# A change to a kernel

A Trainium2 kernel in Tile for eight cores. Each change is traced through the code before it is run; then its result is given, and at the end why.

## The reference

~~~python
import numpy as np
import jax
import jax.numpy as jnp
def _softmax(x, axis=-1):
    return jax.nn.softmax(x, axis=axis)
def _gelu(x):
    return jax.nn.gelu(x, approximate=True)
def _silu(x):
    return jax.nn.silu(x)
def _sigmoid(x):
    return jax.nn.sigmoid(x)
def _layernorm(x, axis=-1, eps=1e-5):
    m = jnp.mean(x, axis=axis, keepdims=True)
    v = jnp.var(x, axis=axis, keepdims=True)
    return (x - m) / jnp.sqrt(v + eps)
def _scatter_add(tgt, idx, src, axis=0):
    return tgt.at[idx].add(src)
def _segment_sum(src, seg, n):
    return jax.ops.segment_sum(src, seg, n)
kernel_name = 'mk_conv_preact_d1_conv_nchw128_13a5b9'
def setup_float32(seed: int = 0):
    np.random.seed(seed)
    _w = jnp.asarray
    def _rec_inputs():
        import jax
        import jax.numpy as jnp
        _gk = jax.random.key(0)
        x = -0.0003929 + 0.9999 * jax.random.normal(jax.random.fold_in(_gk, 1), (2, 128, 256, 256), jnp.float32)
        return x
    x = _rec_inputs()
    def _L0_conv_setup():
        import jax, jax.numpy as jnp
        import numpy as np
        H, N, LMAX, KCH = (128, 64, 256, 2)
        def _ssm_kernel(A_re, A_im, C_re, C_im, log_dt, L):
            A = A_re + 1j * A_im
            C = C_re + 1j * C_im
            dt = jnp.exp(log_dt)
            dtA = dt[:, None] * A
            K = C * (jnp.exp(dtA) - 1.0) / A
            vand = jnp.exp(dtA[:, :, None] * jnp.arange(L, dtype=dtA.real.dtype))
            return 2.0 * jnp.einsum('chn,hnl->chl', K, vand).real
        def _bidir_pad(k, L_in):
            k0, k1 = (k[:1], k[1:])
            fwd = jnp.pad(k0, ((0, 0), (0, 0), (0, L_in)))
            bwd = jnp.pad(k1[..., ::-1], ((0, 0), (0, 0), (L_in, 0)))
            return fwd + bwd
        key = jax.random.key(0)
        ks = jax.random.split(key, 8)
        B, L1, L2 = (2, 256, 256)
        u = jax.random.normal(ks[0], (B, H, L1, L2), jnp.float32)
        D = jax.random.normal(ks[1], (1, H), jnp.float32)
        def kparams(k_c, k_ci, k_dt):
            A_re = -0.5 * jnp.ones((H, N), jnp.float32)
            A_im = jnp.pi * jnp.broadcast_to(jnp.arange(N, dtype=jnp.float32), (H, N))
            C_re = jax.random.normal(k_c, (KCH, H, N), jnp.float32) * 0.5 ** 0.5
            C_im = jax.random.normal(k_ci, (KCH, H, N), jnp.float32) * 0.5 ** 0.5
            log_dt = jax.random.uniform(k_dt, (H,), jnp.float32, minval=np.log(0.001), maxval=np.log(0.1))
            return (A_re, A_im, C_re, C_im, log_dt)
        A_re0, A_im0, C_re0, C_im0, log_dt0 = kparams(ks[2], ks[3], ks[4])
        A_re1, A_im1, C_re1, C_im1, log_dt1 = kparams(ks[5], ks[6], ks[7])
        return {'u': u, 'D': D, 'A_re0': A_re0, 'A_im0': A_im0, 'C_re0': C_re0, 'C_im0': C_im0, 'log_dt0': log_dt0, 'A_re1': A_re1, 'A_im1': A_im1, 'C_re1': C_re1, 'C_im1': C_im1, 'log_dt1': log_dt1}
    _L0_conv_all = _L0_conv_setup()
    _L0_conv_in = {k: v for k, v in _L0_conv_all.items() if k in ('D', 'A_re0', 'A_im0', 'C_re0', 'C_im0', 'log_dt0', 'A_re1', 'A_im1', 'C_re1', 'C_im1', 'log_dt1', )}
    del _L0_conv_all
    return {
        "x": x,
        "L0_conv_D": _L0_conv_in["D"],
        "L0_conv_A_re0": _L0_conv_in["A_re0"],
        "L0_conv_A_im0": _L0_conv_in["A_im0"],
        "L0_conv_C_re0": _L0_conv_in["C_re0"],
        "L0_conv_C_im0": _L0_conv_in["C_im0"],
        "L0_conv_log_dt0": _L0_conv_in["log_dt0"],
        "L0_conv_A_re1": _L0_conv_in["A_re1"],
        "L0_conv_A_im1": _L0_conv_in["A_im1"],
        "L0_conv_C_re1": _L0_conv_in["C_re1"],
        "L0_conv_C_im1": _L0_conv_in["C_im1"],
        "L0_conv_log_dt1": _L0_conv_in["log_dt1"],
    }
def reference_float32(x, L0_conv_D, L0_conv_A_re0, L0_conv_A_im0, L0_conv_C_re0, L0_conv_C_im0, L0_conv_log_dt0, L0_conv_A_re1, L0_conv_A_im1, L0_conv_C_re1, L0_conv_C_im1, L0_conv_log_dt1):
    import jax
    import jax.numpy as jnp
    def _L0_conv_ref(u, D, A_re0, A_im0, C_re0, C_im0, log_dt0, A_re1, A_im1, C_re1, C_im1, log_dt1):
        import jax, jax.numpy as jnp
        import numpy as np
        H, N, LMAX, KCH = (128, 64, 256, 2)
        def _ssm_kernel(A_re, A_im, C_re, C_im, log_dt, L):
            A = A_re + 1j * A_im
            C = C_re + 1j * C_im
            dt = jnp.exp(log_dt)
            dtA = dt[:, None] * A
            K = C * (jnp.exp(dtA) - 1.0) / A
            vand = jnp.exp(dtA[:, :, None] * jnp.arange(L, dtype=dtA.real.dtype))
            return 2.0 * jnp.einsum('chn,hnl->chl', K, vand).real
        def _bidir_pad(k, L_in):
            k0, k1 = (k[:1], k[1:])
            fwd = jnp.pad(k0, ((0, 0), (0, 0), (0, L_in)))
            bwd = jnp.pad(k1[..., ::-1], ((0, 0), (0, 0), (L_in, 0)))
            return fwd + bwd
        B, _, L1, L2 = u.shape
        Lk1, Lk2 = (min(L1, LMAX), min(L2, LMAX))
        k1 = _bidir_pad(_ssm_kernel(A_re0, A_im0, C_re0, C_im0, log_dt0, Lk1), L1)
        k2 = _bidir_pad(_ssm_kernel(A_re1, A_im1, C_re1, C_im1, log_dt1, Lk2), L2)
        P1, P2 = (L1 + Lk1, L2 + Lk2)
        u_f = jnp.fft.rfftn(u, s=(P1, P2), axes=(-2, -1))
        kf1 = jnp.fft.fft(k1, n=P1, axis=-1)
        kf2 = jnp.fft.rfft(k2, n=P2, axis=-1)
        k_f = jnp.einsum('chm,chn->chmn', kf1, kf2)
        y_f = jnp.einsum('bhmn,chmn->bchmn', u_f, k_f)
        y = jnp.fft.irfftn(y_f, s=(P1, P2), axes=(-2, -1))[..., :L1, :L2]
        y = y + jnp.einsum('bhxy,ch->bchxy', u, D)
        return y.reshape(B, -1, L1, L2)
    def _gn(v, G=32, eps=1e-5):
        B_, C_, H_, W_ = v.shape
        g = v.reshape(B_, G, C_ // G, H_, W_)
        m = jnp.mean(g, axis=(2, 3, 4), keepdims=True)
        s = jnp.var(g, axis=(2, 3, 4), keepdims=True)
        return ((g - m) / jnp.sqrt(s + eps)).reshape(v.shape)
    def _ln_c(v, eps=1e-6):
        m = jnp.mean(v, axis=1, keepdims=True)
        s = jnp.var(v, axis=1, keepdims=True)
        return (v - m) / jnp.sqrt(s + eps)
    def _ln_t(v, eps=1e-5):
        m = jnp.mean(v, axis=-1, keepdims=True)
        s = jnp.var(v, axis=-1, keepdims=True)
        return (v - m) / jnp.sqrt(s + eps)
    def _to_tokens(v):
        B_, C_, H_, W_ = v.shape
        return v.reshape(B_, C_, H_ * W_).transpose(0, 2, 1)
    def _from_tokens(t, like):
        B_, C_, H_, W_ = like.shape
        return t.transpose(0, 2, 1).reshape(B_, C_, H_, W_)
    x = x + _L0_conv_ref(_gn(x), L0_conv_D, L0_conv_A_re0, L0_conv_A_im0, L0_conv_C_re0, L0_conv_C_im0, L0_conv_log_dt0, L0_conv_A_re1, L0_conv_A_im1, L0_conv_C_re1, L0_conv_C_im1, L0_conv_log_dt1)
    return x
_drawn_inputs = setup_float32
def setup_float32(seed=0):
    import zlib
    import numpy as np
    out = dict(_drawn_inputs(seed))
    spreads = {'L0_conv_A_re0': (-0.5, 0.2), 'L0_conv_A_re1': (-0.5, 0.2)}
    factors = {}
    for name, (base, spread) in spreads.items():
        noise = np.random.default_rng([zlib.crc32(name.encode()), seed]).standard_normal(out[name].shape)
        drawn = base * np.exp(spread * noise) if base else spread * noise
        out[name] = jnp.asarray(drawn.astype(out[name].dtype))
    for name, factor in factors.items():
        out[name] = (out[name] * factor).astype(out[name].dtype)
    return out
def setup_inputs():
    return {k: jnp.asarray(v).astype(jnp.bfloat16) for k, v in setup_float32(0).items()}
def reference(**inputs):
    out = reference_float32(**{k: v.astype(jnp.float32) for k, v in inputs.items()})
    return jax.tree.map(lambda v: v.astype(jnp.bfloat16), out)
~~~

## The kernel

This version passes the check below.

~~~python
import math
import concourse.bass as bass
from concourse import mybir
from concourse.kernels.custom_comms.operand import get_peer_info
from concourse.libnrt import PhysicalAddress, logical_to_physical_core_id
BF = mybir.dt.bfloat16
F32 = mybir.dt.float32
I32 = mybir.dt.int32
A = mybir.AluOpType
ACTF = mybir.ActivationFunctionType
MAGIC = float(1.5 * 2**23)
PI2 = 2.0 * math.pi
S = 3
NCH = 8
FIRST = (1, 1, 2)
def input_shard_spec():
    ch = ("core_a", "core_b", "hbm")
    spec = {"x": (None, ch, None, None), "L0_conv_D": (None, ch)}
    for k in "01":
        spec["L0_conv_A_re" + k] = (ch, None)
        spec["L0_conv_A_im" + k] = (ch, None)
        spec["L0_conv_C_re" + k] = (None, ch, None)
        spec["L0_conv_C_im" + k] = (None, ch, None)
        spec["L0_conv_log_dt" + k] = (ch,)
    return spec
def pieces(k):
    sizes = FIRST if k == 0 else (4,)
    lo = 0
    for n in sizes:
        yield lo, lo + n
        lo += n
def rev(ap, start, count):
    return bass.AP(ap.tensor, ap.offset + start * ap.ap[1][0], [list(ap.ap[0]), [-ap.ap[1][0], count]])
def bc(ap, dims):
    return bass.AP(ap.tensor, ap.offset, [list(ap.ap[0])] + [list(d) for d in dims])
def kernel(tc, ins, outs):
    nc = tc.nc
    out = outs[0]
    ins = {n: h[tuple(slice(None) for _ in h.shape)] for n, h in ins.items()}
    x = ins["x"]
    ov = out.rearrange("b c (p q) w -> p b c (q w)", p=128)
    xv = x.rearrange("b c (p q) w -> p b c (q w)", p=128)
    with (
        tc.sbuf_pool(name="const", bufs=1) as cp,
        tc.sbuf_pool(name="prep", bufs=1) as pp,
        tc.sbuf_pool(name="work", bufs=3) as wp,
        tc.tile_pool(name="scr", bufs=1, space=bass.MemoryType.DRAM) as dp,
        tc.psum_pool(name="psp", bufs=1) as psp,
        tc.psum_pool(name="pst", bufs=2) as pst,
        tc.psum_pool(name="psw", bufs=1) as psw,
        tc.psum_pool(name="psz", bufs=2) as psz,
        tc.psum_pool(name="psy", bufs=2) as psy,
    ):
        X = [cp.tile([128, 4, 512], BF, name=f"X{k}") for k in range(NCH)]
        O = [cp.tile([128, 4, 512], BF, name=f"O{k}") for k in range(NCH)]
        R = cp.tile([128, 7, S, 4, 512], BF, name="R")
        V_, S_, P_, G_ = nc.vector, nc.scalar, nc.tensor, nc.gpsimd
        nf = len(FIRST)
        shared = tc.collective(replica_groups=[list(range(8))], shared_outs=[R[:]], sems=7 * (S + nf - 1) + S)
        cc = shared.__enter__()
        order = tc.manual_schedule(
            engines={
                mybir.EngineType.PE,
                mybir.EngineType.DVE,
                mybir.EngineType.Activation,
                mybir.EngineType.SP,
                mybir.EngineType.Pool,
            }
        )
        order.__enter__()
        S_.preload_act_table(ACTF.Exp)
        idle = cp.tile([128, 256], BF, name="idle")
        V_.memset(idle[:], 0.0)
        ident = cp.tile([64, 64], BF, name="ident")
        V_.memset(ident[:], 0.0)
        li = cp.tile([128, 40], I32, name="li")
        spare = psw.tile([128, 256], F32, name="spare")
        def warm(n):
            for _ in range(n):
                P_.matmul(spare[:], idle[:, 0:128], idle[:], start=True, stop=True)
        pA = cp.tile([16, 2, 2, 64], BF, name="pA")
        pC = cp.tile([32, 2, 2, 64], BF, name="pC")
        ldt = cp.tile([128, 2, 16], BF, name="ldt")
        Db = cp.tile([128, 16], BF, name="Db")
        def load_x(k):
            g, b = k // 2, k % 2
            nc.sync.dma_start(out=X[k][:], in_=xv[:, b, 4 * g : 4 * g + 4])
        for k in range(2):
            nc.sync.dma_start(out=pA[:, 1, k], in_=ins[f"L0_conv_A_im{k}"])
            S_.dma_start(out=pA[:, 0, k], in_=ins[f"L0_conv_A_re{k}"])
            G_.dma_start(out=ldt[:, k], in_=ins[f"L0_conv_log_dt{k}"].partition_broadcast(128))
        for k in range(2):
            nc.sync.dma_start(out=pC[:, 1, k], in_=ins[f"L0_conv_C_im{k}"].rearrange("d h n -> (d h) n"))
            S_.dma_start(out=pC[:, 0, k], in_=ins[f"L0_conv_C_re{k}"].rearrange("d h n -> (d h) n"))
        G_.affine_select(
            out=ident[:], in_=ident[:], compare_op=A.not_equal, fill=1.0, base=0, pattern=[[-1, 64]], channel_multiplier=1
        )
        G_.iota(li[:, 0:8], pattern=[[32, 8]], base=0, channel_multiplier=0)
        G_.iota(li[:, 8:40], pattern=[[1, 32]], base=0, channel_multiplier=0)
        G_.dma_start(out=Db[:], in_=ins["L0_conv_D"].rearrange("o h -> (o h)").partition_broadcast(128))
        for k in range(5):
            load_x(k)
        warm(14)
        power = cp.tile([128, 1], F32, name="power")
        V_.memset(power[:], -0.5)
        L = cp.tile([128, 40], F32, name="L")
        phi = cp.tile([128, 5], F32, name="phi")
        for half, vals in enumerate(((0.25, 0.5, 0.25, 0.25, 0.0), (0.5, -0.25, 0.0, 0.25, 0.0))):
            for j, v in enumerate(vals):
                V_.memset(phi[64 * half : 64 * half + 64, j : j + 1], v)
        ones = cp.tile([128, 128], F32, name="ones")
        V_.memset(ones[:], 1.0 / (128.0 * 2048.0))
        column = cp.tile([128, 1], BF, name="column")
        V_.memset(column[:], 1.0)
        V_.tensor_copy(L[:], li[:])
        PTA = pst.tile([128, 2, 4, 2, 4], F32, name="PTA", tag="tb")
        PTC = pst.tile([128, 4, 4, 2, 4], F32, name="PTC", tag="tb")
        halves = [slice(0, 64), slice(64, 128)]
        for rows in halves:
            for j in range(2):
                for k in range(2):
                    P_.matmul(PTA[rows, j, :, k, :], pA[:, j, k], ident[0:16, 0:16], start=True, stop=True)
        for rows in halves:
            for j in range(2):
                for k in range(2):
                    P_.matmul(PTC[rows, 2 * j : 2 * j + 2, :, k, :], pC[:, j, k], ident[0:32, 0:32], start=True, stop=True)
        warm(7)
        dt = cp.tile([128, 32], F32, name="dt")
        S_.activation(
            dt[:].rearrange("p (g k h) -> p k g h", g=4, k=2), ldt[:].rearrange("p k (g h) -> p k g h", g=4), ACTF.Exp
        )
        PA = cp.tile([128, 2, 32], F32, name="PA")
        PC = cp.tile([128, 4, 32], F32, name="PC")
        ar = cp.tile([128, 32], F32, name="ar")
        at = cp.tile([128, 32], F32, name="at")
        V_.tensor_copy(PA[:], PTA[:].rearrange("p j g k h -> p j (g k h)"))
        V_.tensor_tensor(ar[:], PA[:, 0], dt[:], A.mult)
        XE = [pp.tile([128, 8, 40], F32, name=f"xe{g}") for g in range(4)]
        SB = [pp.tile([128, 144 if g == 0 else 128], F32, name=f"sb{g}") for g in range(4)]
        SV = [pp.tile([128, 8, 32], F32, name=f"sv{g}") for g in range(4)]
        E1 = cp.tile([128, 32], F32, name="E1")
        S_.activation(E1[:], ar[:], ACTF.Exp)
        def amplitudes(g, engine):
            xl = XE[g]
            engine.tensor_tensor(xl[:], bc(ar[:, 8 * g :], [[1, 8], [0, 40]]), bc(L[:], [[0, 8], [1, 40]]), A.mult)
            S_.activation(xl[:], xl[:], ACTF.Exp)
        def phases(g):
            e8 = at[:, 8 * g :]
            n = 144 if g == 0 else 128
            ya = pp.tile([128, 8, 8], F32, name=f"ya{g}", tag="ya", bufs=2)
            ta = pp.tile([128, 144], F32, name=f"ta{g}", tag="ta", bufs=2)
            yb = pp.tile([128, 8, 32], F32, name=f"yb{g}", tag="yb", bufs=2)
            tv = yb[:].rearrange("p e b -> p (e b)")
            ra = pp.tile([128, 144], F32, name=f"ra{g}", tag="ra")
            rv = pp.tile([128, 256], F32, name=f"rv{g}", tag="rv")
            V_.tensor_tensor(ya[:], bc(e8, [[1, 8], [0, 8]]), bc(L[:], [[0, 8], [1, 8]]), A.mult)
            V_.tensor_tensor(yb[:], bc(e8, [[1, 8], [0, 32]]), bc(L[:, 8:40], [[0, 8], [1, 32]]), A.mult)
            V_.tensor_tensor(
                ta[:, 0:128].rearrange("p (v e a) -> p v e a", v=2, e=8),
                bc(ya[:], [[0, 2], [8, 8], [1, 8]]),
                bc(phi[:], [[1, 2], [0, 8], [0, 8]]),
                A.add,
            )
            if g == 0:
                one_step(ta[:, 128:144], 0, 8)
            V_.tensor_scalar(tv, tv, phi[:, 2:3], None, A.add)
            V_.tensor_scalar(ra[:, 0:n], ta[:, 0:n], MAGIC, MAGIC, A.add, A.subtract)
            V_.tensor_scalar(rv[:], tv, MAGIC, MAGIC, A.add, A.subtract)
            V_.tensor_tensor(ra[:, 0:n], ta[:, 0:n], ra[:, 0:n], A.subtract)
            if g == 0:
                V_.reciprocal(inv[:, :, 0:8], inv[:, :, 0:8])
            V_.tensor_tensor(rv[:], tv, rv[:], A.subtract)
            S_.activation(SB[g][:], ra[:, 0:n], ACTF.Sin, scale=PI2)
            S_.activation(SV[g][:].rearrange("p e b -> p (e b)"), rv[:], ACTF.Sin, scale=PI2)
        def one_step(dst, lo, n):
            V_.tensor_tensor(
                dst.rearrange("p (v e) -> p v e", v=2),
                bc(at[:, lo:], [[0, 2], [1, n]]),
                bc(phi[:, 3:5], [[1, 2], [0, n]]),
                A.add,
            )
        V_.scalar_tensor_tensor(at[:], PA[:, 1], 1.0 / PI2, dt[:], A.mult, A.mult)
        amplitudes(0, G_)
        S_.preload_act_table(ACTF.Sin)
        def small(name, n=1):
            return cp.tile([128, n, 32], F32, name=name)
        sq, inv, wv, q1, q2, Gv = small("sq", 2), small("inv"), small("wv", 2), small("q1", 4), small("q2", 4), small("Gv", 4)
        ec, h1, h2 = small("ec", 2), small("h1", 4), small("h2", 4)
        K = small("K", 4)
        G_.tensor_tensor(sq[:], PA[:], PA[:], A.mult)
        G_.tensor_tensor(inv[:, 0], sq[:, 0], sq[:, 1], A.add)
        def ratios(lo, n):
            e = slice(lo, lo + n)
            G_.tensor_tensor(wv[:, :, e], PA[:, :, e], bc(inv[:, 0, lo:], [[0, 2], [1, n]]), A.mult)
            G_.tensor_tensor(q1[:, :, e], PC[:, :, e], bc(wv[:, 0, lo:], [[0, 4], [1, n]]), A.mult)
            G_.tensor_tensor(q2[:, :, e], PC[:, :, e], bc(wv[:, 1, lo:], [[0, 4], [1, n]]), A.mult)
            G_.tensor_tensor(Gv[:, 0:2, e], q1[:, 0:2, e], q2[:, 2:4, e], A.add)
            G_.tensor_tensor(Gv[:, 2:4, e], q1[:, 2:4, e], q2[:, 0:2, e], A.subtract)
        def step_factor(engine, lo, n, turn):
            e = slice(lo, lo + n)
            engine.tensor_tensor(
                ec[:, :, e], turn.rearrange("p (v e) -> p v e", v=2), bc(E1[:, lo:], [[0, 2], [1, n]]), A.mult
            )
            yield
            engine.tensor_scalar(ec[:, 0, e], ec[:, 0, e], 1.0, None, A.subtract)
            engine.tensor_tensor(h2[:, :, e], Gv[:, :, e], bc(ec[:, 1, lo:], [[0, 4], [1, n]]), A.mult)
            engine.tensor_tensor(h1[:, :, e], Gv[:, :, e], bc(ec[:, 0, lo:], [[0, 4], [1, n]]), A.mult)
            yield
            engine.tensor_tensor(K[:, 0:2, e], h1[:, 0:2, e], h2[:, 2:4, e], A.subtract)
            engine.tensor_tensor(K[:, 2:4, e], h1[:, 2:4, e], h2[:, 0:2, e], A.add)
            yield
        phases(0)
        V_.tensor_scalar(PC[:], PTC[:].rearrange("p j g k h -> p j (g k h)"), 2.0, None, A.mult)
        ratios(0, 8)
        XN, ends = {}, {}
        def stats(k):
            g = k // 2
            mv = wp.tile([128, 2], F32, name=f"mv{k}", tag="mv")
            st = wp.tile([128, 4], F32, name=f"st{k}", tag="st")
            sc = wp.tile([128, 2, 4], F32, name=f"sc{k}", tag="sc")
            sp = psp.tile([128, 4], F32, name=f"sp{k}", tag="sp")
            XN[k] = wp.tile([128, 4, 512], BF, name=f"xn{k}", tag="xn", bufs=2)
            def squares():
                S_.activation(O[k][:], X[k][:], ACTF.Square, accum_out=mv[:, 1:2])
            def sums():
                for i in range(16):
                    c, w = divmod(i, 4)
                    P_.matmul(sp[:, 0:1], X[k][:, c, 128 * w : 128 * w + 128], column[:], start=i == 0, stop=i == 15)
                V_.tensor_copy(mv[:, 0:1], sp[:, 0:1])
            def total():
                P_.matmul(sp[:, 2:4], ones[:], mv[:], start=True, stop=True)
                V_.tensor_copy(st[:, 0:2], sp[:, 2:4])
                V_.tensor_tensor(st[:, 2:3], st[:, 0:1], st[:, 0:1], A.mult)
                V_.tensor_tensor(st[:, 3:4], st[:, 1:2], st[:, 2:3], A.subtract)
                V_.tensor_scalar(st[:, 3:4], st[:, 3:4], 0.0, 1e-5, A.max, A.add)
            def root():
                v, y, w = st[:, 3:4], st[:, 1:2], st[:, 2:3]
                if k < 2:
                    G_.tensor_tensor(y, v, power[:], A.pow)
                    return
                yi = y.bitcast(I32)
                V_.tensor_scalar(yi, v.bitcast(I32), 1, None, A.logical_shift_right)
                V_.tensor_scalar(yi, yi, -1, 0x5F3759DF, A.mult, A.add)
                for _ in range(3):
                    V_.scalar_tensor_tensor(w, y, v, y, A.mult, A.mult)
                    V_.tensor_scalar(w, w, -0.5, 1.5, A.mult, A.add)
                    V_.tensor_tensor(y, y, w, A.mult)
            def scales():
                V_.scalar_tensor_tensor(st[:, 2:3], st[:, 0:1], -1.0, st[:, 1:2], A.mult, A.mult)
                d4 = Db[:, 4 * g : 4 * g + 4]
                V_.tensor_scalar(sc[:, 0], d4, st[:, 1:2], 1.0, A.mult, A.add)
                V_.tensor_scalar(sc[:, 1], d4, st[:, 2:3], None, A.mult)
            def normal(c):
                cs = slice(c, c + 1) if k == 0 else slice(0, 4)
                V_.tensor_scalar(XN[k][:, cs], X[k][:, cs], st[:, 1:2], st[:, 2:3], A.mult, A.add)
            def skip(c):
                lo, hi = sc[:, 0, c : c + 1], sc[:, 1, c : c + 1]
                S_.activation(O[k][:, c], X[k][:, c], ACTF.Identity, bias=hi, scale=lo)
            return dict(squares=squares, sums=sums, total=total, root=root, scales=scales, normal=normal, skip=skip)
        first = stats(0)
        first["squares"]()
        first["sums"]()
        def backwards(ap, n):
            return bass.AP(ap.tensor, ap.offset + n - 1, [list(ap.ap[0]), [-1, n]])
        KS = {}
        def taps(g):
            xe, sb, sv = XE[g], SB[g], SV[g]
            own = step_factor(V_, 0, 8, sb[:, 128:144]) if g == 0 else iter(())
            next(own, None)
            V_.tensor_tensor(
                sb[:, 0:128].rearrange("p (v e a) -> p v e a", v=2, e=8),
                sb[:, 0:128].rearrange("p (v e a) -> p v e a", v=2, e=8),
                bc(xe[:], [[0, 2], [40, 8], [1, 8]]),
                A.mult,
            )
            next(own, None)
            V_.tensor_tensor(sv[:], sv[:], xe[:, :, 8:40], A.mult)
            next(own, None)
            M = pp.tile([128, 2, 8, 8], F32, name=f"M{g}", tag="M", bufs=2)
            t = pp.tile([128, 2, 8, 8], F32, name=f"t{g}", tag="t", bufs=2)
            for c in range(2):
                for dst, part in ((M, 0), (t, 1)):
                    first, way = (7, -1) if c == 0 else (0, 1)
                    V_.tensor_tensor(
                        dst[:, c],
                        bc(K[:, 2 * part + c, 8 * g :], [[1, 8], [0, 8]]),
                        bc(sb[:, 64 * part + first :], [[8, 8], [way, 8]]),
                        A.mult,
                    )
            V_.tensor_tensor(M[:], M[:], t[:], A.add)
            KS[g] = pp.tile([8, 8, 2, 32], BF, name=f"ks{g}", tag="ks", bufs=2)
            kp = [pst.tile([8, 4, 2, 32], F32, name=f"kp{g}{v}", tag="tb") for v in range(2)]
            for e in range(8):
                P_.matmul(kp[e // 4][:, e % 4, 0], M[:, 0, e], backwards(sv[:, e], 32), start=True, stop=True)
                P_.matmul(kp[e // 4][:, e % 4, 1], M[:, 1, e], sv[:, e], start=True, stop=True)
            yield
            for v in range(2):
                S_.activation(KS[g][:].rearrange("a (h v) c b -> a v h c b", v=2)[:, v], kp[v][:], ACTF.Copy)
            yield
        T = {}
        def toeplitz(g, queue):
            scr = dp.tile([8, 512], BF, name=f"scr{g}")
            queue.dma_start(out=scr[:].rearrange("e (c a b) -> a e c b", c=2, a=8), in_=KS[g][:])
            parts = ((0, 1), (1, 3)) if g == 0 else ((0, 4),)
            for lo, n in parts:
                t = cp.tile([128, n, 2, 258], BF, name=f"T{g}{lo}")
                for c in range(n):
                    T[4 * g + lo + c] = t[:, c, 0], t[:, c, 1]
                queue.dma_start(
                    out=t[:].rearrange("p h v f -> p (h v) f")[:, :, 0:257],
                    in_=bass.AP(scr[:].tensor, scr[:].offset + 1024 * lo, [[2, 128], [512, 2 * n], [1, 257]]),
                )
        def gather(k):
            def rsem(r, i):
                return cc.sems[(r - 1) * (S + nf - 1) + (k % S if i == 0 else S + i - 1)]
            credit = cc.sems[7 * (S + nf - 1) :]
            b, g, s = k % 2, k // 2, k % S
            for arm in tc.SwitchCoreId([mybir.EngineType.Pool, mybir.EngineType.SP], n=128):
                rank = arm.logical % 8
                base = arm.logical - rank
                def pa(r):
                    phys = logical_to_physical_core_id(base + r, arm.node_id_4, trn_type="TRN2")
                    return PhysicalAddress.from_phys(phys, node_id=arm.pa.node_id)
                if rank == 0:
                    if k == 0:
                        cc.wait_entry_barrier(synchronizes=[R[:]])
                    for i, (lo, hi) in enumerate(pieces(k)):
                        nc.sync.dma_start(out=ov[:, b, 4 * g + lo : 4 * g + hi], in_=O[k][:, lo:hi])
                        for r in range(1, 8):
                            slot = R[:, r - 1, s, lo:hi]
                            n = get_peer_info(pa(r), arm.pa).peer_dma_mask.bit_count()
                            cc.wait_inc(rsem(r, i), n, acquire=[slot])
                            ch = 16 * r + 4 * g
                            nc.sync.dma_start(out=ov[:, b, ch + lo : ch + hi], in_=slot)
                    if 0 <= k - 1 < NCH - S:
                        for r in range(1, 8):
                            to = get_peer_info(arm.pa, pa(r))
                            one = to.peer_dma_mask & -to.peer_dma_mask
                            cc.remote_sem_update(
                                credit[(k - 1) % S],
                                pid=to.peer_pid,
                                routing_id=to.peer_routing_id,
                                dma_engine_mask=one,
                                release=[R[:, r - 1, (k - 1) % S]],
                            )
                else:
                    to = get_peer_info(arm.pa, pa(0))
                    if k >= S:
                        cc.wait_inc(credit[s], 1, block_collective=True)
                    for i, (lo, hi) in enumerate(pieces(k)):
                        cc.remote_dma(
                            R[:, rank - 1, s, lo:hi],
                            O[k][:, lo:hi],
                            remote_sem=rsem(rank, i),
                            pid=to.peer_pid,
                            routing_id=to.peer_routing_id,
                            dma_engine_mask=to.peer_dma_mask,
                        )
        def rows_pass(n):
            k, c = divmod(n, 4)
            t1, xi = T[4 * (k // 2) + c][0], XN[k][:, c]
            z = psz.tile([128, 2, 256], F32, name=f"z{n}", tag="z")
            for cq in range(2):
                for rq in range(2):
                    lhs = bass.AP(xi.tensor, xi.offset + 256 * rq + cq, [list(xi.ap[0]), [2, 128]])
                    P_.matmul(z[:, cq], lhs, rev(t1, 255 + rq, 256), start=rq == 0, stop=rq == 1)
            zs = wp.tile([128, 2, 256], BF, name=f"zs{n}", tag="zs")
            ends[2] = S_.activation(zs[:], z[:], ACTF.Copy)
            return zs
        def columns_pass(n, zs):
            k, c = divmod(n, 4)
            t2 = T[4 * (k // 2) + c][1]
            y = psy.tile([128, 2, 256], F32, name=f"y{n}", tag="y")
            for iq in range(2):
                for cq in range(2):
                    zi = zs[:, cq]
                    lhs = bass.AP(zi.tensor, zi.offset + iq, [list(zi.ap[0]), [2, 128]])
                    ends[1] = P_.matmul(y[:, iq], lhs, rev(t2, 255 + cq, 256), start=cq == 0, stop=cq == 1)
            ends[0] = V_.tensor_tensor(O[k][:, c], y[:].rearrange("p q w -> p (q w)"), O[k][:, c], A.add)
        def convs(k, between=None):
            held = None
            for c in range(4):
                n = 4 * k + c
                zs = rows_pass(n)
                if held:
                    columns_pass(*held)
                held = n, zs
                if between:
                    between(c)
            columns_pass(*held)
        warm(30)
        one = taps(0)
        next(one)
        rest = cp.tile([128, 2, 48], F32, name="rest")
        turn = cp.tile([128, 48], F32, name="turn")
        one_step(rest[:, 0], 8, 24)
        V_.tensor_scalar(rest[:, 1], rest[:, 0], MAGIC, MAGIC, A.add, A.subtract)
        V_.reciprocal(inv[:, :, 8:32], inv[:, :, 8:32])
        V_.tensor_tensor(rest[:, 1], rest[:, 0], rest[:, 1], A.subtract)
        S_.activation(turn[:], rest[:, 1], ACTF.Sin, scale=PI2)
        next(one)
        toeplitz(0, nc.sync)
        for k in range(5, NCH):
            load_x(k)
        S_.preload_act_table(ACTF.Exp)
        for g in range(1, 4):
            amplitudes(g, G_)
        S_.preload_act_table(ACTF.Sin)
        ratios(8, 24)
        for _ in step_factor(G_, 8, 24, turn[:]):
            pass
        phases(1)
        first["total"]()
        first["root"]()
        warm(24)
        first["scales"]()
        for c in range(4):
            first["normal"](c)
        first["skip"](0)
        second = stats(1)
        def between(c):
            if c == 1:
                two = taps(1)
                next(two)
                first["skip"](1)
                next(two)
                toeplitz(1, G_)
            elif c:
                first["skip"](c)
        convs(0, between)
        behind = [ends[j].ins for j in range(3)]
        gather(0)
        second["squares"]()
        second["sums"]()
        second["total"]()
        second["root"]()
        second["scales"]()
        second["normal"](0)
        second["skip"](0)
        convs(1, lambda c: second["skip"](c + 1) if c < 3 else None)
        order.__exit__(None, None, None)
        with tc.issue_after(behind[0]), tc.issue_after(behind[1]), tc.issue_after(behind[2]):
            gather(1)
            for k in range(2, NCH):
                one = stats(k)
                for name in ("squares", "sums", "total", "root", "scales"):
                    one[name]()
                one["normal"](0)
                for c in range(4):
                    one["skip"](c)
                if k < 4:
                    phases(k)
                    for _ in taps(k):
                        pass
                    toeplitz(k, G_)
                convs(k)
                gather(k)
        shared.__exit__(None, None, None)
~~~

## The check

Each version is built for the chip and then run in the instruction-level simulator with its race detector on. The run must end, and the outputs must be finite and agree with the reference within bounds. A version can fail by a data race, a semaphore race, a deadlock, NaN or inf, wrong values, a read of memory that it has not written, or a refusal by the build. The simulator fills memory that was never written with NaN and refuses most reads of bytes that still belong to an earlier tile. Tile gives a tile its slot at its first write; tiles of one tag take their slots in the order in which the code first writes them, while other ready work may be reordered; a deadlock over slots is found when the kernel is built.

## Change 1, to the kernel above

~~~diff
--- before.py
+++ after.py
@@ -82,25 +82,26 @@
         pC = cp.tile([32, 2, 2, 64], BF, name="pC")
         ldt = cp.tile([128, 2, 16], BF, name="ldt")
         Db = cp.tile([128, 16], BF, name="Db")
-        def load_x(k):
+        def load_x(k, queue=nc.sync):
             g, b = k // 2, k % 2
-            nc.sync.dma_start(out=X[k][:], in_=xv[:, b, 4 * g : 4 * g + 4])
+            queue.dma_start(out=X[k][:], in_=xv[:, b, 4 * g : 4 * g + 4])
         for k in range(2):
             nc.sync.dma_start(out=pA[:, 1, k], in_=ins[f"L0_conv_A_im{k}"])
             S_.dma_start(out=pA[:, 0, k], in_=ins[f"L0_conv_A_re{k}"])
-            G_.dma_start(out=ldt[:, k], in_=ins[f"L0_conv_log_dt{k}"].partition_broadcast(128))
-        for k in range(2):
-            nc.sync.dma_start(out=pC[:, 1, k], in_=ins[f"L0_conv_C_im{k}"].rearrange("d h n -> (d h) n"))
-            S_.dma_start(out=pC[:, 0, k], in_=ins[f"L0_conv_C_re{k}"].rearrange("d h n -> (d h) n"))
+        for k, queue in enumerate((nc.sync, G_)):
+            queue.dma_start(out=ldt[:, k], in_=ins[f"L0_conv_log_dt{k}"].partition_broadcast(128))
+        for j, k, queue in ((0, 0, S_), (1, 0, nc.sync), (0, 1, S_), (1, 1, G_)):
+            queue.dma_start(
+                out=pC[:, j, k], in_=ins[f"L0_conv_C_{'im' if j else 're'}{k}"].rearrange("d h n -> (d h) n")
+            )
         G_.affine_select(
             out=ident[:], in_=ident[:], compare_op=A.not_equal, fill=1.0, base=0, pattern=[[-1, 64]], channel_multiplier=1
         )
         G_.iota(li[:, 0:8], pattern=[[32, 8]], base=0, channel_multiplier=0)
         G_.iota(li[:, 8:40], pattern=[[1, 32]], base=0, channel_multiplier=0)
         G_.dma_start(out=Db[:], in_=ins["L0_conv_D"].rearrange("o h -> (o h)").partition_broadcast(128))
-        for k in range(5):
+        for k in range(4):
             load_x(k)
-        warm(14)
         power = cp.tile([128, 1], F32, name="power")
         V_.memset(power[:], -0.5)
         L = cp.tile([128, 40], F32, name="L")
@@ -163,6 +164,7 @@
             )
             if g == 0:
                 one_step(ta[:, 128:144], 0, 8)
+                V_.tensor_scalar(PC[:], PTC[:].rearrange("p j g k h -> p j (g k h)"), 2.0, None, A.mult)
             V_.tensor_scalar(tv, tv, phi[:, 2:3], None, A.add)
             V_.tensor_scalar(ra[:, 0:n], ta[:, 0:n], MAGIC, MAGIC, A.add, A.subtract)
             V_.tensor_scalar(rv[:], tv, MAGIC, MAGIC, A.add, A.subtract)
@@ -210,7 +212,6 @@
             engine.tensor_tensor(K[:, 2:4, e], h1[:, 2:4, e], h2[:, 0:2, e], A.add)
             yield
         phases(0)
-        V_.tensor_scalar(PC[:], PTC[:].rearrange("p j g k h -> p j (g k h)"), 2.0, None, A.mult)
         ratios(0, 8)
         XN, ends = {}, {}
         def stats(k):
@@ -255,6 +256,9 @@
                 V_.tensor_scalar(XN[k][:, cs], X[k][:, cs], st[:, 1:2], st[:, 2:3], A.mult, A.add)
             def skip(c):
                 lo, hi = sc[:, 0, c : c + 1], sc[:, 1, c : c + 1]
+                if k == 0 and c == 0:
+                    V_.tensor_scalar(O[k][:, c], X[k][:, c], lo, hi, A.mult, A.add)
+                    return
                 S_.activation(O[k][:, c], X[k][:, c], ACTF.Identity, bias=hi, scale=lo)
             return dict(squares=squares, sums=sums, total=total, root=root, scales=scales, normal=normal, skip=skip)
         first = stats(0)
@@ -288,6 +292,7 @@
                         A.mult,
                     )
             V_.tensor_tensor(M[:], M[:], t[:], A.add)
+            yield
             KS[g] = pp.tile([8, 8, 2, 32], BF, name=f"ks{g}", tag="ks", bufs=2)
             kp = [pst.tile([8, 4, 2, 32], F32, name=f"kp{g}{v}", tag="tb") for v in range(2)]
             for e in range(8):
@@ -301,6 +306,7 @@
         def toeplitz(g, queue):
             scr = dp.tile([8, 512], BF, name=f"scr{g}")
             queue.dma_start(out=scr[:].rearrange("e (c a b) -> a e c b", c=2, a=8), in_=KS[g][:])
+            yield
             parts = ((0, 1), (1, 3)) if g == 0 else ((0, 4),)
             for lo, n in parts:
                 t = cp.tile([128, n, 2, 258], BF, name=f"T{g}{lo}")
@@ -310,11 +316,12 @@
                     out=t[:].rearrange("p h v f -> p (h v) f")[:, :, 0:257],
                     in_=bass.AP(scr[:].tensor, scr[:].offset + 1024 * lo, [[2, 128], [512, 2 * n], [1, 257]]),
                 )
-        def gather(k):
+        def gather(k, which=range(nf)):
             def rsem(r, i):
                 return cc.sems[(r - 1) * (S + nf - 1) + (k % S if i == 0 else S + i - 1)]
             credit = cc.sems[7 * (S + nf - 1) :]
             b, g, s = k % 2, k // 2, k % S
+            travel = [(i, lo, hi) for i, (lo, hi) in enumerate(pieces(k)) if i in which]
             for arm in tc.SwitchCoreId([mybir.EngineType.Pool, mybir.EngineType.SP], n=128):
                 rank = arm.logical % 8
                 base = arm.logical - rank
@@ -322,9 +329,9 @@
                     phys = logical_to_physical_core_id(base + r, arm.node_id_4, trn_type="TRN2")
                     return PhysicalAddress.from_phys(phys, node_id=arm.pa.node_id)
                 if rank == 0:
-                    if k == 0:
+                    if k == 0 and 0 in which:
                         cc.wait_entry_barrier(synchronizes=[R[:]])
-                    for i, (lo, hi) in enumerate(pieces(k)):
+                    for i, lo, hi in travel:
                         nc.sync.dma_start(out=ov[:, b, 4 * g + lo : 4 * g + hi], in_=O[k][:, lo:hi])
                         for r in range(1, 8):
                             slot = R[:, r - 1, s, lo:hi]
@@ -347,7 +354,7 @@
                     to = get_peer_info(arm.pa, pa(0))
                     if k >= S:
                         cc.wait_inc(credit[s], 1, block_collective=True)
-                    for i, (lo, hi) in enumerate(pieces(k)):
+                    for i, lo, hi in travel:
                         cc.remote_dma(
                             R[:, rank - 1, s, lo:hi],
                             O[k][:, lo:hi],
@@ -385,10 +392,13 @@
                 if held:
                     columns_pass(*held)
                 held = n, zs
+                if n == 0:
+                    columns_pass(*held)
+                    held = None
                 if between:
                     between(c)
             columns_pass(*held)
-        warm(30)
+        warm(10)
         one = taps(0)
         next(one)
         rest = cp.tile([128, 2, 48], F32, name="rest")
@@ -399,39 +409,50 @@
         V_.tensor_tensor(rest[:, 1], rest[:, 0], rest[:, 1], A.subtract)
         S_.activation(turn[:], rest[:, 1], ACTF.Sin, scale=PI2)
         next(one)
-        toeplitz(0, nc.sync)
-        for k in range(5, NCH):
-            load_x(k)
+        next(one)
+        load = toeplitz(0, nc.sync)
+        next(load)
+        load_x(4)
+        next(load, None)
+        load_x(5)
+        load_x(6)
         S_.preload_act_table(ACTF.Exp)
         for g in range(1, 4):
             amplitudes(g, G_)
         S_.preload_act_table(ACTF.Sin)
         ratios(8, 24)
+        first["total"]()
+        first["root"]()
         for _ in step_factor(G_, 8, 24, turn[:]):
             pass
         phases(1)
-        first["total"]()
-        first["root"]()
-        warm(24)
+        warm(10)
+        second = stats(1)
+        second["sums"]()
+        warm(10)
         first["scales"]()
-        for c in range(4):
+        first["normal"](0)
+        first["skip"](0)
+        for c in range(1, 4):
             first["normal"](c)
-        first["skip"](0)
-        second = stats(1)
+        two = taps(1)
+        next(two)
+        late = toeplitz(1, G_)
         def between(c):
-            if c == 1:
-                two = taps(1)
+            if c == 0:
                 next(two)
-                first["skip"](1)
                 next(two)
-                toeplitz(1, G_)
-            elif c:
-                first["skip"](c)
+                gather(0, (0,))
+                load_x(7, G_)
+                next(late)
+                gather(0, (1,))
+                next(late, None)
+            if c < 3:
+                first["skip"](c + 1)
         convs(0, between)
         behind = [ends[j].ins for j in range(3)]
-        gather(0)
+        gather(0, (2,))
         second["squares"]()
-        second["sums"]()
         second["total"]()
         second["root"]()
         second["scales"]()
@@ -452,7 +473,8 @@
                     phases(k)
                     for _ in taps(k):
                         pass
-                    toeplitz(k, G_)
+                    for _ in toeplitz(k, G_):
+                        pass
                 convs(k)
                 gather(k)
         shared.__exit__(None, None, None)
~~~

### Trace

1. The hunks in diff order, as facts only.
   - `load_x` gains a `queue` argument. The `ldt` and `pC` loads spread over SP, Activation and Pool. The first loop loads X0 to X3, and `warm(14)` goes.
   - The `PC` scaling from `PTC` moves into `phases(0)`.
   - `skip` for k == 0, c == 0 moves from `S_` to `V_`.
   - `taps` gains a yield after `M`. `toeplitz` becomes a generator with a yield after the `scr` write.
   - `gather` takes `which` and filters `pieces(k)` into `travel`. The barrier is limited to the call with 0 in `which`.
   - `convs` runs `columns_pass(0)` directly after `rows_pass(0)`.
   - The warm counts shrink. `first["total"]`, `stats(1)`, `second["sums"]` and the start of `taps(1)` move earlier.
   - `between` is rewritten and gather 0 is split into three calls. The loop for k ≥ 2 drains the `toeplitz` generator.

2. Loads: does every input byte still arrive before its first read? `enumerate((nc.sync, G_))` gives ldt[:,0] and ldt[:,1]. The tuples (0,0), (1,0), (0,1), (1,1) fill all four `pC[:, j, k]`, with "im" where j is 1, as before. X0–X3 load first, then `load_x(4)`, `load_x(5)`, `load_x(6)`, and `load_x(7, G_)` inside `between(0)`. All eight are traced before `stats(k)` for k ≥ 4. These are plain bf16 copies with neither cast nor transpose, which the Trainium skill's DMA page allows from the GpSimd queue. This closes.

3. `PC`: is it written before `ratios(0, 8)`? `phases(0)` contains `V_.tensor_scalar(PC[:], PTC[:]...)` under `if g == 0`, and `ratios(0, 8)` is called after `phases(0)`. The PTC matmuls are traced well before that. VectorE reads one PSUM input and writes SBUF. `inv` is also defined before the call. Closed by `phases(0)` standing ahead of `ratios(0, 8)`.

4. Generators: does each `next` reach the intended yield? For `taps(0)`, the first next ends after `M`, the second after the kp matmuls, and the third after the KS copies. Three calls are made before `toeplitz(0, nc.sync)`. For `taps(1)`, one call is made before `between` and two inside it, so KS1 exists before `next(late)`. `load` and `late` each receive two nexts, so T[0..3] and T[4..7] are set before `rows_pass(0)` and `rows_pass(8)`. For k of 2 and 3 the for loop exhausts the generator.

5. PTA is read by the `PA` copy and PTC by the `PC` scaling. Both reads precede the kp0 matmuls. kp0 is read at the third next of `taps(0)`, before kp1 is written in `between(0)`. No slot waits on a later release.

6. Tag "sp" has one slot. `second["sums"]()` first writes sp1. The last read of sp0 is `V_.tensor_copy(st[:, 0:2], sp[:, 2:4])` in `first["total"]()`, which now precedes `warm(10)` and `stats(1)`. So sp0 frees first. "mv", "st" and "sc" hold three tiles each, and "xn" holds two, for k = 0 and 1. mv1[:,0:1] comes from `sums` and mv1[:,1:2] from the later `squares`, both before `second["total"]()`. No deadlock appears here.

7. `skip(0)` on VectorE: the operands are bf16 X and O in SBUF with two fp32 `[P,1]` scalars from `sc`, which share a dtype as the skill's Vector page requires. `first["scales"]()` precedes it. `squares` on ScalarE wrote O[0] earlier as scratch for its accumulator output, and that overlap is an ordinary tracked dependence. It is legal.

8. `convs(0)` by hand.
   - c = 0: `rows_pass(0)`, then `columns_pass(0)`, `held = None`, then `between(0)`.
   - c = 1: `rows_pass(1)`, no columns pass because held is None, then `between(1)`.
   - c = 2: `rows_pass(2)`, `columns_pass(1)`, `between(2)`.
   - c = 3: `rows_pass(3)`, `columns_pass(2)`, `between(3)`, then `columns_pass(3)` after the loop.
   Each of channels 0 to 3 gets one columns pass, and `ends` is filled.

9. `skip` must precede `columns_pass` for the same channel, because the latter adds into O[0][:, c]. `skip(0)` is before `convs(0)`. `between(0)` gives skip(1), before `columns_pass(1)` in trip 2. `between(1)` gives skip(2), before `columns_pass(2)` in trip 3. `between(2)` gives skip(3), before `columns_pass(3)`. These adds are sound.

10. Does each part of gather 0 read finished channels? `FIRST = (1, 1, 2)` makes pieces 0:1, 1:2 and 2:4.
    - `gather(0, (0,))` sends O[0][:, 0:1] in `between(0)`, after `skip(0)` and `columns_pass(0)`. It is finished.
    - `gather(0, (1,))` sends O[0][:, 1:2], and it also stands under `if c == 0`. By step 8, `columns_pass(1)` comes only in trip c = 2. By step 9, `skip(1)` is the last statement of `between(0)`, after this gather.
    - `gather(0, (2,))` sends 2:4 after `convs(0)`. It is finished.

11. What does O[0][:, 1] hold at the middle call? The only earlier writer is `S_.activation(O[0][:], X[0][:], ACTF.Square, ...)` in `first["squares"]()`. So the bytes are x², written and finite. Dependencies follow trace order: the gather's read comes after the Square write, and the later `skip(1)` is a write after that read. No wait can bring the later `skip(1)` or `columns_pass(1)` result into it.

12. Is channel 1 sent again? The only gather calls for k = 0 carry (0,), (1,) and (2,), and the last covers just lo:hi = 2:4. Core 0 writes `ov[:, b, 4*g+1 : 4*g+2]` from its own stale O[0], and ranks 1 to 7 push their stale slices to R slot 0, which core 0 copies to channels 16r + 1. Batch 0, channels 1, 17, ..., 113 therefore end as x². That is eight channels of 128 in one of two batches, 1/32 of the output, with errors of order one.

13. Could that surface first as a race? `skip(1)` now rewrites O[0][:, 1] after a remote DMA that reads it. How the builder waits for local completion of `cc.remote_dma` is not printed, so a race there stays possible but unshown.

14. Semaphores of the split: for k = 0 and rank r the indices are (r−1)·5 + 0, +3 and +4, one wait per piece, matched by one remote DMA each. The barrier runs once, at piece 0, before any R read. Credit updates need k − 1 ≥ 0, so none occur in these calls. For k ≥ 1, `pieces(k)` has only i = 0, which is in the default `range(nf)`. For k = 0, core 0 waits only on pieces that its peers send without waiting for credit, so no cycle forms in these calls.

15. Weighing: loads, slots, generators and semaphores close. The premature `gather(0, (1,))` is certain on every schedule that keeps trace-order dependencies, and its data are finite, initialised and wrong. A race on the later rewrite of O[0][:, 1] is only possible. The forecast is finite output that departs from the reference in eight channels of batch 0.

Verdict before the run: it gives wrong values (chance of passing: 3 in 100).

### Result

The version gave wrong values.

~~~text
AssertionError: relative error 2.073456e-01 > 2e-2
assert 0.20734563512733245 < 0.02
~~~

## Trying a fix

Steps 10 to 12 found this fault. The message's relative error 2.073456e-01, against the bound 2e-2, fits `gather(0, (1,))` shipping x² in eight channels of batch 0. The repair must trace that call after `columns_pass(1)`; `between(2)` is the first hook that does.

~~~diff
--- before.py
+++ after.py
@@ -446,6 +446,7 @@
                 load_x(7, G_)
                 next(late)
+                next(late, None)
+            if c == 2:
                 gather(0, (1,))
-                next(late, None)
             if c < 3:
                 first["skip"](c + 1)
~~~

In trip c = 2, `columns_pass(1)` is traced before `between(2)`, and `skip(1)` came in `between(0)`, so the slice sent is final and nothing rewrites it. The pieces still go out once each in the order 0, 1, 2 with the same semaphores. Pool and SP wait only for earlier DVE work, so no cycle appears. The remaining risk is a race around the moved send. A pass is likely. Chance of passing: 88 in 100.

The patched version passed the check.

The pass, in the simulator and not on a chip, confirms that the early send of piece 1 was the fault; it does not say how much of 0.207 each plane made. The patch cures it and gives up the send of piece 1 in trip 0. A call straight after `columns_pass(1)` in `convs` would serve too. "Pool and SP wait only for earlier DVE work" is false: rank 0's SP copies of `slot` also wait for the peers' sends.

## Why change 1 failed

The deciding rule is that dependences follow trace order: a read takes the last write traced before it, and no wait reaches a later one. Before the change the single `gather(0)` stood after `convs(0, between)`, behind every `skip` and `columns_pass` of k = 0. A chip would be harmed too, because the program itself sends the wrong bytes, whatever the timing; not run on a chip.

The trace in hindsight. The forecast was right, by the real cause. Steps 8 to 12 decided it: the trip in which `columns_pass(1)` runs, `skip(1)` standing after the middle gather, the Square scratch as the only earlier content, and no second send.

Step 13 rested on the unprinted local completion of `cc.remote_dma`. The reported failure is wrong values, not a race, and the patched version no longer rewrites `O[0][:, 1]` after sending it, so it lacks that doubt. Its pass also supports the closings on loads, slots, generators and split semaphores in the simulator.

To carry over. When a send of one slice of a buffer is moved into a pipelined loop, list every write of that slice that the sent value needs and confirm that the last of them is traced before the send. Check this per trip where the pipeline finishes slice c one trip late.
